# Re-timed step schedule: split projection copies into their own items, direct SBUF-to-SBUF shift rows, staggered weight waits, and new slots for mask, drain, divide, norm and pow

A Trainium2 kernel in raw Bass, reviewed for correctness before it was run.

## The reference

~~~python
import numpy as np
import jax
import jax.numpy as jnp
def _softmax(x, axis=-1):
    return jax.nn.softmax(x, axis=axis)
def _gelu(x):
    return jax.nn.gelu(x, approximate=True)
def _silu(x):
    return jax.nn.silu(x)
def _sigmoid(x):
    return jax.nn.sigmoid(x)
def _layernorm(x, axis=-1, eps=1e-05):
    m = jnp.mean(x, axis=axis, keepdims=True)
    v = jnp.var(x, axis=axis, keepdims=True)
    return (x - m) / jnp.sqrt(v + eps)
def _scatter_add(tgt, idx, src, axis=0):
    return tgt.at[idx].add(src)
def _segment_sum(src, seg, n):
    return jax.ops.segment_sum(src, seg, n)
kernel_name = 'mk_adj_resnorm_d1_adj_r2_a34b3f'
def setup_inputs(seed: int=0):
    np.random.seed(seed)
    _w = jnp.asarray
    def _rec_inputs():
        import jax
        import jax.numpy as jnp
        _gk = jax.random.key(seed)
        x = -0.000929 + 1 * jax.random.normal(jax.random.fold_in(_gk, 1), (8, 1024, 128), jnp.float32)
        _a = jax.random.bernoulli(jax.random.fold_in(_gk, 2), 0.015625, (8, 1024, 1024))
        adj = _a.astype(jnp.int32)
        return (x, adj)
    x, adj = _rec_inputs()
    def _L0_gnn_setup():
        import jax, jax.numpy as jnp
        import numpy as np
        B, N, E, H = (2, 1024, 128, 4)
        DK = E // H
        key = jax.random.key(seed)
        ks = jax.random.split(key, 7)
        xav = lambda k, shape, fan_in, fan_out: jax.random.uniform(k, shape, minval=-1.0, maxval=1.0, dtype=jnp.float32) * np.sqrt(6.0 / (fan_in + fan_out))
        return {'node_embeddings': jax.random.normal(ks[0], (B, N, E), dtype=jnp.float32), 'adjacency_matrices': jax.random.randint(ks[1], (B, N, N), 0, 2, dtype=jnp.int32), 'Wq': xav(ks[2], (H, E, DK), E, DK), 'Wk': xav(ks[3], (H, E, DK), E, DK), 'Wv': xav(ks[4], (H, E, DK), E, DK), 'Wo': xav(ks[5], (E, E), E, E), 'bo': jnp.zeros((E,), dtype=jnp.float32)}
    _L0_gnn_all = _L0_gnn_setup()
    _L0_gnn_in = {k: v for k, v in _L0_gnn_all.items() if k in ('Wq', 'Wk', 'Wv', 'Wo', 'bo')}
    del _L0_gnn_all
    return {'x': x, 'adj': adj, 'L0_gnn_Wq': _L0_gnn_in['Wq'], 'L0_gnn_Wk': _L0_gnn_in['Wk'], 'L0_gnn_Wv': _L0_gnn_in['Wv'], 'L0_gnn_Wo': _L0_gnn_in['Wo'], 'L0_gnn_bo': _L0_gnn_in['bo']}
def reference(x, adj, L0_gnn_Wq, L0_gnn_Wk, L0_gnn_Wv, L0_gnn_Wo, L0_gnn_bo):
    import jax
    import jax.numpy as jnp
    def _L0_gnn_ref(node_embeddings, adjacency_matrices, Wq, Wk, Wv, Wo, bo):
        import jax, jax.numpy as jnp
        import numpy as np
        B, N, E, H = (2, 1024, 128, 4)
        DK = E // H
        Q = jnp.einsum('bnd,hde->bhne', node_embeddings, Wq)
        K = jnp.einsum('bnd,hde->bhne', node_embeddings, Wk)
        V = jnp.einsum('bnd,hde->bhne', node_embeddings, Wv)
        scale = 1.0 / np.sqrt(DK).astype(np.float32)
        scores = jnp.einsum('bhne,bhme->bhnm', Q, K) * scale
        mask = adjacency_matrices[:, None, :, :] > 0
        scores = jnp.where(mask, scores, -jnp.inf)
        attn = jax.nn.softmax(scores, axis=-1)
        heads = jnp.einsum('bhnm,bhme->bhne', attn, V)
        concat = heads.transpose(0, 2, 1, 3).reshape(node_embeddings.shape[0], node_embeddings.shape[1], E)
        return concat @ Wo.T + bo
    x = _layernorm(x + _L0_gnn_ref(x, adj, L0_gnn_Wq, L0_gnn_Wk, L0_gnn_Wv, L0_gnn_Wo, L0_gnn_bo), axis=-1)
    return x
_drawn_inputs = setup_inputs
def setup_inputs(seed=0):
    import zlib
    import numpy as np
    out = dict(_drawn_inputs(seed))
    spreads = {'L0_gnn_bo': (0.0, 0.1)}
    factors = {}
    for name, (base, spread) in spreads.items():
        noise = np.random.default_rng([zlib.crc32(name.encode()), seed]).standard_normal(out[name].shape)
        drawn = base * np.exp(spread * noise) if base else spread * noise
        out[name] = jnp.asarray(drawn.astype(out[name].dtype))
    for name, factor in factors.items():
        out[name] = (out[name] * factor).astype(out[name].dtype)
    return out
~~~

## The kernel before

This version passed the check below.

~~~python
from contextlib import ExitStack
import concourse.bass as bass
from concourse import mybir
F32 = mybir.dt.float32
F32R = mybir.dt.float32r
BF16 = mybir.dt.bfloat16
I32 = mybir.dt.int32
ALU = mybir.AluOpType
ACT = mybir.ActivationFunctionType
P = 128
MASKED = -1e30
LOWEST = -1e20
EPS = 1e-5
def build_kernel(nc, x, x_cols, adj, wq, wk, wv, wo_t, bo, out):
    B, N, E = x.shape
    H = wq.shape[1] // 32
    DK = E // H
    SCALE = float(DK) ** -0.5
    HALF = 512
    STEPS = B * N // HALF
    NB = HALF // P
    MT = N // P
    TILES = MT * H
    SUMMED = 4
    RING = 4
    SHIFT_ROW = 3 * DK
    STACK_DMAS = 3 * H * 2
    ADDS = (SUMMED - 1) * (MT // SUMMED)
    assert (E, H, DK, N) == (128, 4, 32, 1024)
    adj_blocks = adj.rearrange("b (t p) m -> (b t) p m", p=P)
    x_steps = x.rearrange("b (t c p) e -> (b t) p c e", p=P, c=NB)
    out_steps = out.rearrange("b (t c p) e -> (b t) p c e", p=P, c=NB)
    def order(s):
        after = {j: [] for j in range(TILES)}
        if s < STEPS - 1:
            for i in range(NB * H):
                after[i * 25 // (NB * H)].append(("max", i // H, i % H))
            after[27].append(("shift",))
        if s % 2 == 0 and s < STEPS - 2:
            after[4].append(("q",))
            after[7].append(("k",))
            after[12].append(("v",))
        if s < STEPS - 2:
            after[0].append(("adj", 2))
            for c in range(NB):
                after[4 + 6 * c].append(("mask", 2, c))
        for i in range(MT // SUMMED):
            for g in range(i * SUMMED + 1, i * SUMMED + SUMMED):
                after[H * g + H - 1].append(("add", g))
        after[25].append(("denoms", s, 0))
        if s >= 1:
            after[4].append(("drain", 0))
            after[9].append(("denoms", s - 1, 1))
            after[10].append(("drain", 1))
            for c in range(NB):
                after[11 + 2 * c].append(("recip", c))
            after[18].append(("divide",))
            after[26].append(("project",))
            after[29].append(("pow",))
        if s >= 2:
            after[6].append(("norm", 2))
        items = []
        for j in range(TILES):
            items.append(("scores", j))
            if j % H == H - 1:
                g = j // H - 1
                if g >= 0:
                    items.append(("values", s, g))
                elif s >= 1:
                    items.append(("values", s - 1, MT - 1))
            items += after[j]
        return items
    JOBS = ("max", "shift", "q", "k", "v", "project")
    BEFORE = ([("q",), ("k",), ("v",), ("adj", 1)] + [("mask", 1, c) for c in range(NB)] + [("adj", 2)]
              + [("max", c, h) for c in range(NB) for h in range(H)] + [("mask", 2, c) for c in range(NB)]
              + [("shift",)])
    AFTER = ([("values", STEPS - 1, MT - 1), ("drain", 0), ("norm", 2), ("denoms", STEPS - 1, 1), ("drain", 1)]
             + [("recip", c) for c in range(NB)] + [("divide",), ("project",), ("pow",), ("norm", 1)])
    def jobs_in(items):
        return sum(i[0] in JOBS for i in items)
    first_job = {-1: 0, 0: jobs_in(BEFORE)}
    for s in range(STEPS):
        first_job[s + 1] = first_job[s] + jobs_in(order(s))
    LOOP = 3
    PER = first_job[6] - first_job[2]
    assert PER == first_job[10] - first_job[6] == first_job[14] - first_job[10] and PER % 2 == 0
    shift_dram = nc.dram_tensor("shift_dram", (H * NB, P), F32, kind="Internal").ap()
    with ExitStack() as ctx:
        def sb(name, shape, dt):
            return ctx.enter_context(nc.sbuf_tensor(name, shape, dt))
        def sem(name):
            return ctx.enter_context(nc.semaphore(name))
        ident = sb("ident", [P, P], F32)
        ident_bf = sb("ident_bf", [P, P], BF16)
        ones = sb("ones", [P, DK], F32)
        wq_sb = sb("wq_sb", [P, P], F32)
        wk_sb = sb("wk_sb", [P, P], F32)
        wv_sb = sb("wv_sb", [P, P], F32)
        wo_sb = sb("wo_sb", [P, P], F32)
        bo_sb = sb("bo_sb", [P, E], F32)
        minus_half = sb("minus_half", [P, NB], F32)
        adj_in = sb("adj_in", [P, 2, N], I32)
        mask = sb("mask", [P, 4, NB, N], BF16)
        x_t = sb("x_t", [P, N], F32)
        q_hi = sb("q_hi", [P, N], F32R)
        q_lo = sb("q_lo", [P, N], F32R)
        k_hi = sb("k_hi", [P, N], F32R)
        k_lo = sb("k_lo", [P, N], F32R)
        q_stack = [sb(f"q_stack{i}", [SHIFT_ROW + 1, 2, H, HALF], F32R) for i in range(2)]
        k_stack = [sb(f"k_stack{i}", [SHIFT_ROW + 1, H, N], F32R) for i in range(2)]
        values = [sb(f"values{i}", [P, MT, P], F32) for i in range(2)]
        masked_scores = sb("masked_scores", [P, 2, N], BF16)
        row_max = sb("row_max", [P, H, NB], F32)
        shift_t = sb("shift_t", [H * NB, P], F32R)
        probs = sb("probs", [P, RING, H, HALF], F32)
        prob_sums = sb("prob_sums", [P, MT // SUMMED, H, HALF], F32)
        heads_sum = sb("heads_sum", [P, HALF], F32)
        denoms = sb("denoms", [P, HALF], F32)
        recips = sb("recips", [P, HALF], F32)
        concat = sb("concat", [P, HALF], F32)
        x_res = sb("x_res", [P, NB, E], F32)
        res_bias = sb("res_bias", [P, NB, E], F32)
        y = sb("y", [P, NB, E], F32)
        stats = sb("stats", [P, NB, 6], F32)
        moments = sb("moments", [P, NB, 2], F32)
        var_eps = sb("var_eps", [P, NB], F32)
        rstd = sb("rstd", [P, NB], F32)
        y_norm = sb("y_norm", [P, 2, NB, E], F32)
        job = [ctx.enter_context(nc.psum_tensor(f"job{i}", [P, N], F32)) for i in range(2)]
        scores = [ctx.enter_context(nc.psum_tensor(f"scores{i}", [P, HALF], F32)) for i in range(2)]
        heads_acc = ctx.enter_context(nc.psum_tensor("heads_acc", [P, HALF], F32))
        denom_acc = ctx.enter_context(nc.psum_tensor("denom_acc", [P, HALF], F32))
        weights_loaded = sem("weights_loaded")
        x_loaded = sem("x_loaded")
        res_loaded = sem("res_loaded")
        adj_loaded = [sem(f"adj_loaded{i}") for i in range(2)]
        stacks_loaded = sem("stacks_loaded")
        shift_out = sem("shift_out")
        shift_loaded = sem("shift_loaded")
        stored = [sem(f"stored{i}") for i in range(2)]
        sums_added = sem("sums_added")
        denoms_done = sem("denoms_done")
        fills = sem("fills")
        consts = sem("consts")
        masks_made = sem("masks_made")
        job_full = [sem(f"job_full{i}") for i in range(2)]
        job_free = [sem(f"job_free{i}") for i in range(2)]
        scores_ready = sem("scores_ready")
        probs_ready = sem("probs_ready")
        values_done = sem("values_done")
        hi_ready = sem("hi_ready")
        v_ready = sem("v_ready")
        lo_ready = sem("lo_ready")
        shift_t_ready = sem("shift_t_ready")
        drained = sem("drained")
        recips_ready = sem("recips_ready")
        res_bias_ready = sem("res_bias_ready")
        concat_ready = sem("concat_ready")
        stats_ready = sem("stats_ready")
        moments_ready = sem("moments_ready")
        var_ready = sem("var_ready")
        rstd_ready = sem("rstd_ready")
        norm_ready = sem("norm_ready")
        waited = sem("waited")
        block = ctx.enter_context(nc.Block())
        def count(turn, s, per, more=0):
            n = max(per * s + more, 0)
            return n if isinstance(turn, int) else turn * (4 * per) + n
        def graphs(turn, s, per, more=0):
            n = max(per * (s // 2) + more, 0)
            return n if isinstance(turn, int) else turn * (2 * per) + n
        def settle(eng, turn):
            if not isinstance(turn, int):
                eng.sem_inc(waited, 1)
        def uses(turn, n):
            return n // 2 if isinstance(turn, int) else turn * (PER // 2) + n // 2
        def run(eng, part):
            def items(turn, s, listed):
                n = first_job[s]
                for item in listed:
                    part(turn, s, item, n)
                    n += item[0] in JOBS
            items(0, -1, BEFORE)
            for s in range(2):
                items(0, s, order(s))
            with eng.Fori(0, LOOP) as turn:
                for s in range(2, 6):
                    items(turn, s, order(s))
            for s in range(4 * LOOP + 2, STEPS):
                items(0, s, order(s))
            items(0, STEPS, AFTER)
        @block.sync
        def _(sp):
            sp.dma_start(x_t[:], x_cols[0]).then_inc(x_loaded, 16)
            sp.dma_start(wq_sb[:], wq).then_inc(weights_loaded, 16)
            sp.dma_start(wk_sb[:], wk).then_inc(weights_loaded, 16)
            sp.dma_start(wv_sb[:], wv).then_inc(weights_loaded, 16)
            sp.dma_start(wo_sb[:], wo_t).then_inc(weights_loaded, 16)
            sp.dma_start(bo_sb[:], bo.partition_broadcast(P)).then_inc(weights_loaded, 16)
            def stacks(turn, s, which):
                hi, lo = (q_hi, q_lo) if which == "q" else (k_hi, k_lo)
                par = ((s + 2) // 2) % 2
                sp.wait_ge(lo_ready, graphs(turn, s + 2, 2, 1 if which == "q" else 2))
                settle(sp, turn)
                if s >= 1:
                    sp.wait_ge(scores_ready, count(turn, s, TILES))
                    settle(sp, turn)
                for row, part in enumerate((hi, lo, hi) if which == "q" else (hi, hi, lo)):
                    for h in range(H):
                        src = part[DK * h:DK * h + DK, :].bitcast(F32)
                        if which == "q":
                            dst = q_stack[par][DK * row:DK * row + DK, :, h, :].bitcast(F32)
                            src = src.rearrange("p (t n) -> p t n", t=2)
                        else:
                            dst = k_stack[par][DK * row:DK * row + DK, h, :].bitcast(F32)
                        sp.dma_start(dst, src).then_inc(stacks_loaded, 16)
            def part(turn, s, item, n):
                if item == ("scores", 0) and s % 2 == 0 and s < STEPS - 2:
                    sp.wait_ge(v_ready, graphs(turn, s + 2, 1))
                    settle(sp, turn)
                    sp.dma_start(x_t[:], x_cols[graphs(turn, s + 2, 1)]).then_inc(x_loaded, 16)
                if item[0] in "qk":
                    stacks(turn, s if s >= 0 else -2, item[0])
                if item[0] == "adj":
                    to = s + item[1]
                    for c in range(2):
                        if to > 0:
                            sp.wait_ge(masks_made, count(turn, to, NB, c - 1))
                            settle(sp, turn)
                        sp.dma_start(adj_in[:, c, :], adj_blocks[count(turn, to, NB, c)]).then_inc(adj_loaded[c], 16)
                if item[0] == "mask" and item[2] < 2:
                    to, c = s + item[1], item[2]
                    sp.wait_ge(masks_made, count(turn, to, NB, c + 1))
                    settle(sp, turn)
                    sp.dma_start(adj_in[:, c, :], adj_blocks[count(turn, to, NB, c + 2)]).then_inc(adj_loaded[c], 16)
                if item[0] == "shift":
                    sp.wait_ge(shift_t_ready, count(turn, s + 1, 1, 1))
                    settle(sp, turn)
                    sp.dma_start(shift_dram, shift_t[:].bitcast(F32)).then_inc(shift_out, 16)
                    sp.wait_ge(shift_out, count(turn, s + 1, 16, 16))
                    settle(sp, turn)
                    dst = q_stack[((s + 1) // 2) % 2][SHIFT_ROW:SHIFT_ROW + 1, (s + 1) % 2, :, :]
                    sp.dma_start(dst.bitcast(F32).rearrange("p h n -> p (h n)"),
                                 shift_dram.rearrange("(o r) n -> o (r n)", o=1)).then_inc(shift_loaded, 16)
                if item == ("scores", 2):
                    sp.wait_ge(res_bias_ready, count(turn, s, 1))
                    settle(sp, turn)
                    sp.dma_start(x_res[:], x_steps[count(turn, s, 1)]).then_inc(res_loaded, 16)
                if item[0] == "norm":
                    d = item[1]
                    sp.wait_ge(norm_ready, count(turn, s - d, NB, NB))
                    k = (s - d) % 2
                    settle(sp, turn)
                    sp.dma_start(out_steps[count(turn, s - d, 1)], y_norm[:, k]).then_inc(stored[k], 16)
            run(sp, part)
            for k in range(2):
                sp.wait_ge(stored[k], 16 * STEPS // 2)
        @block.gpsimd
        def _(pool):
            for k, t in enumerate((ident, ident_bf)):
                nc.gpsimd.memset(t[:], 0.0).then_inc(consts, 1)
                pool.wait_ge(consts, 2 * k + 1)
                nc.gpsimd.affine_select(out=t[:], in_=t[:], compare_op=ALU.not_equal, fill=1.0, base=0,
                                        pattern=[[-1, P]], channel_multiplier=1).then_inc(consts, 1)
            def part(turn, s, item, n):
                if item[0] == "add":
                    g = item[1]
                    i, k = g // SUMMED, g % SUMMED
                    so_far = (SUMMED - 1) * i + k - 1
                    pool.wait_ge(probs_ready, count(turn, s, TILES, H * (g + 1)))
                    if k == 1:
                        pool.wait_ge(denoms_done, count(turn, s, 2, i - 1))
                        before = probs[:, (g - 1) % RING]
                    else:
                        pool.wait_ge(sums_added, count(turn, s, ADDS, so_far))
                        before = prob_sums[:, i]
                    nc.gpsimd.tensor_tensor(prob_sums[:, i].rearrange("p h n -> p (h n)"),
                                            before.rearrange("p h n -> p (h n)"),
                                            probs[:, g % RING].rearrange("p h n -> p (h n)"),
                                            ALU.add).then_inc(sums_added, 1)
                if item == ("drain", 0):
                    pool.wait_ge(res_loaded, count(turn, s, 16))
                    pool.wait_ge(weights_loaded, 16 * 5)
                    pool.wait_ge(moments_ready, count(turn, s - 1, NB))
                    nc.gpsimd.tensor_tensor(res_bias[:], x_res[:],
                                            bo_sb[:].unsqueeze(1).broadcast_to([P, NB, E]), ALU.add).then_inc(res_bias_ready, 1)
                if item[0] == "divide":
                    pool.wait_ge(recips_ready, count(turn, s, NB))
                    pool.wait_ge(drained, count(turn, s, 2))
                    nc.gpsimd.tensor_tensor(concat[:], heads_sum[:], recips[:], ALU.mult).then_inc(concat_ready, 1)
                if item[0] == "pow":
                    pool.wait_ge(moments_ready, count(turn, s, NB))
                    pool.wait_ge(norm_ready, count(turn, s - 1, NB))
                    settle(pool, turn)
                    nc.gpsimd.tensor_scalar(var_eps[:], moments[:, :, 1], EPS, None, ALU.add).then_inc(var_ready, 1)
                    pool.wait_ge(var_ready, count(turn, s, 1))
                    pool.wait_ge(fills, 4)
                    nc.gpsimd.tensor_tensor(rstd[:], var_eps[:], minus_half[:], ALU.pow).then_inc(rstd_ready, 1)
            run(pool, part)
        @block.tensor
        def _(pe):
            pe.wait_ge(fills, 4)
            pe.wait_ge(consts, 4)
            pe.wait_ge(weights_loaded, 16 * 5)
            def part(turn, s, item, n):
                kind = item[0]
                if kind == "scores":
                    mt, h = item[1] // H, item[1] % H
                    par, half = (s // 2) % 2, s % 2
                    t = item[1]
                    if t == 0:
                        pe.wait_ge(shift_loaded, count(turn, s, 16, 16))
                    pe.wait_ge(probs_ready, count(turn, s, TILES, t - 1))
                    bank = scores[t % 2]
                    nc.tensor.matmul(bank[:], k_stack[par][:, h, mt * P:mt * P + P], q_stack[par][:, half, h, :],
                                     start=True, stop=False, skip_group_check=True)
                    for c in range(NB):
                        last = nc.tensor.matmul(bank[:, c * P:c * P + P], mask[:, s % 4, c, mt * P:mt * P + P],
                                                ident_bf[:], start=False, stop=(c == NB - 1), skip_group_check=True)
                    last.then_inc(scores_ready, 1)
                if kind == "values":
                    at, g = item[1], item[2]
                    d = at - s
                    pe.wait_ge(probs_ready, count(turn, s, TILES, d * TILES + H * (g + 1)))
                    if g == 0:
                        pe.wait_ge(drained, count(turn, s, 2, -1))
                        pe.wait_ge(v_ready, graphs(turn, s - s % 2, 1, 1))
                    for h in range(H):
                        last = nc.tensor.matmul(heads_acc[DK * h:DK * h + DK, :],
                                                values[(at // 2) % 2][:, g, DK * h:DK * h + DK], probs[:, g % RING, h, :],
                                                start=(g == 0), stop=(g == MT - 1))
                    last.then_inc(values_done, 1)
                if kind == "denoms":
                    at, i = item[1:]
                    pe.wait_ge(sums_added, count(turn, at, ADDS, (SUMMED - 1) * (i + 1)))
                    if i == 0:
                        pe.wait_ge(drained, count(turn, s, 2))
                    for h in range(H):
                        last = nc.tensor.matmul(denom_acc[DK * h:DK * h + DK, :], ones[:], prob_sums[:, i, h, :],
                                                start=(i == 0), stop=(i == MT // SUMMED - 1))
                    last.then_inc(denoms_done, 1)
                if kind not in JOBS:
                    return
                slot = n % 2
                pe.wait_ge(job_free[slot], uses(turn, n))
                if kind == "max":
                    c, h = item[1:]
                    nxt = s + 1
                    if (c, h) == (0, 0) and nxt % 2 == 0:
                        pe.wait_ge(stacks_loaded, graphs(turn, nxt, 16 * STACK_DMAS, 16 * STACK_DMAS))
                    q_t, k_t = q_stack[(nxt // 2) % 2], k_stack[(nxt // 2) % 2]
                    for i in range(2):
                        last = nc.tensor.matmul(job[slot][:, i * HALF:i * HALF + HALF],
                                                q_t[0:SHIFT_ROW, nxt % 2, h, c * P:c * P + P],
                                                k_t[0:SHIFT_ROW, h, i * HALF:i * HALF + HALF], start=True, stop=True)
                elif kind == "shift":
                    pe.wait_ge(job_free[1 - slot], uses(turn, n + 1))
                    last = nc.tensor.transpose(job[slot][0:H * NB, 0:P], row_max[:], ident[:])
                elif kind in "qk":
                    if kind == "q":
                        pe.wait_ge(x_loaded, graphs(turn, s + 2 if s >= 0 else 0, 16, 16))
                    for i in range(2):
                        last = nc.tensor.matmul(job[slot][:, i * HALF:i * HALF + HALF], (wq_sb if kind == "q" else wk_sb)[:],
                                                x_t[:, i * HALF:i * HALF + HALF], start=True, stop=True)
                elif kind == "v":
                    for t in range(MT):
                        last = nc.tensor.matmul(job[slot][:, t * P:t * P + P], x_t[:, t * P:t * P + P], wv_sb[:],
                                                start=True, stop=True)
                elif kind == "project":
                    pe.wait_ge(concat_ready, count(turn, s, 1))
                    for c in range(NB):
                        last = nc.tensor.matmul(job[slot][:, c * E:c * E + E], concat[:, c * P:c * P + P], wo_sb[:],
                                                start=True, stop=True)
                last.then_inc(job_full[slot], 1)
            run(pe, part)
        @block.scalar
        def _(act):
            def adds_before(turn, s, groups):
                more, g = divmod(groups, MT)
                i, k = divmod(g, SUMMED)
                return count(turn, s + more, ADDS, (SUMMED - 1) * i + (0 if k == 0 else max(k - 1, 1)))
            def part(turn, s, item, n):
                kind, slot = item[0], n % 2
                if kind == "scores":
                    t = item[1]
                    act.wait_ge(scores_ready, count(turn, s, TILES, t + 1))
                    if t % H == 0:
                        act.wait_ge(values_done, count(turn, s, MT, t // H - RING + 1))
                        act.wait_ge(sums_added, adds_before(turn, s, t // H - RING + 1))
                    nc.scalar.activation(probs[:, (t // H) % RING, t % H, :], scores[t % 2][:], ACT.Exp,
                                         scale=SCALE).then_inc(probs_ready, 1)
                if item == ("drain", 0):
                    act.wait_ge(values_done, count(turn, s, MT))
                    act.wait_ge(concat_ready, count(turn, s, 1, -1))
                    nc.scalar.copy(heads_sum[:], heads_acc[:]).then_inc(drained, 1)
                if item == ("drain", 1):
                    act.wait_ge(denoms_done, count(turn, s, 2))
                    act.wait_ge(recips_ready, count(turn, s - 1, NB))
                    nc.scalar.copy(denoms[:], denom_acc[:]).then_inc(drained, 1)
                if kind in ("shift", "q", "k", "v"):
                    act.wait_ge(job_full[slot], uses(turn, n + 2))
                if kind == "shift":
                    act.wait_ge(shift_loaded, count(turn, s + 1, 16))
                    nc.scalar.mul(shift_t[:], job[slot][0:H * NB, 0:P], -1.0).then_inc(shift_t_ready, 1)
                if kind in "qk":
                    act.wait_ge(stacks_loaded, graphs(turn, s + 2 if s >= 0 else 0, 16 * STACK_DMAS))
                    nc.scalar.copy((q_hi if kind == "q" else k_hi)[:], job[slot][:]).then_inc(hi_ready, 1)
                if kind == "v":
                    if s >= 2:
                        act.wait_ge(values_done, count(turn, s, MT))
                    g = (s + 2) // 2 if s >= 0 else 0
                    nc.scalar.copy(values[g % 2][:].rearrange("p t e -> p (t e)"), job[slot][:]).then_inc(v_ready, 1)
                if kind in ("shift", "v"):
                    ready, per = {"shift": (shift_t_ready, count(turn, s + 1, 1, 1)),
                                  "v": (v_ready, graphs(turn, s + 2 if s >= 0 else 0, 1, 1))}[kind]
                    act.wait_ge(ready, per)
                    act.sem_inc(job_free[slot], 1)
            run(act, part)
        @block.vector
        def _(dve):
            nc.vector.memset(ones[:], 1.0).then_inc(fills, 1)
            nc.vector.memset(minus_half[:], -0.5).then_inc(fills, 1)
            for i in range(2):
                nc.vector.memset(k_stack[i][SHIFT_ROW:SHIFT_ROW + 1].bitcast(F32), 1.0).then_inc(fills, 1)
            def part(turn, s, item, n):
                kind, slot = item[0], n % 2
                if kind in ("max", "project"):
                    dve.wait_ge(job_full[slot], uses(turn, n + 2))
                if kind == "max":
                    c, h = item[1:]
                    dve.wait_ge(masks_made, count(turn, s + 1, NB, c + 1))
                    settle(dve, turn)
                    nc.vector.tensor_tensor_reduce(out=masked_scores[:, slot, :], in0=job[slot][:],
                                                   in1=mask[:, (s + 1) % 4, c, :], scale=1.0, scalar=LOWEST,
                                                   op0=ALU.add, op1=ALU.max,
                                                   accum_out=row_max[:, h, c:c + 1]).then_inc(job_free[slot], 1)
                if kind in "qk":
                    g_hi = graphs(turn, s + 2 if s >= 0 else 0, 2, 1 if kind == "q" else 2)
                    dve.wait_ge(hi_ready, g_hi)
                    hi, lo = (q_hi, q_lo) if kind == "q" else (k_hi, k_lo)
                    nc.vector.tensor_tensor(lo[:], job[slot][:], hi[:].bitcast(F32), ALU.subtract).then_inc(lo_ready, 1)
                    dve.wait_ge(lo_ready, g_hi)
                    dve.sem_inc(job_free[slot], 1)
                if kind == "recip":
                    c = item[1]
                    dve.wait_ge(drained, count(turn, s, 2))
                    if c == 0:
                        dve.wait_ge(concat_ready, count(turn, s, 1, -1))
                    nc.vector.reciprocal(recips[:, c * P:c * P + P], denoms[:, c * P:c * P + P]).then_inc(recips_ready, 1)
                if kind == "project":
                    dve.wait_ge(res_bias_ready, count(turn, s, 1))
                    nc.vector.tensor_tensor(y[:], job[slot][:, 0:NB * E].rearrange("p (c e) -> p c e", c=NB),
                                            res_bias[:], ALU.add).then_inc(job_free[slot], 1)
                    dve.wait_ge(job_free[slot], uses(turn, n + 2))
                    for c in range(NB):
                        nc.vector.bn_stats(stats[:, c, :], y[:, c, :]).then_inc(stats_ready, 1)
                    for c in range(NB):
                        dve.wait_ge(stats_ready, count(turn, s - 1, NB, c + 1))
                        settle(dve, turn)
                        nc.vector.bn_aggr(moments[:, c, :], stats[:, c, :]).then_inc(moments_ready, 1)
                if kind == "mask":
                    to, c = s + item[1], item[2]
                    dve.wait_ge(adj_loaded[c % 2], count(turn, to, 32, 16 * (c // 2 + 1)))
                    if to >= 4:
                        dve.wait_ge(scores_ready, count(turn, to - 3, TILES))
                    nc.vector.tensor_scalar(mask[:, to % 4, c, :], adj_in[:, c % 2, :], 0, MASKED,
                                            ALU.is_le, ALU.mult).then_inc(masks_made, 1)
                if kind == "norm":
                    d = item[1]
                    dve.wait_ge(rstd_ready, count(turn, s - d, 1, 1))
                    if s - d >= 2:
                        dve.wait_ge(stored[(s - d) % 2], stores(turn, s - d))
                    for c in range(NB):
                        nc.vector.tensor_scalar(y_norm[:, (s - d) % 2, c, :], y[:, c, :], moments[:, c, 0:1],
                                                rstd[:, c:c + 1], ALU.subtract, ALU.mult).then_inc(norm_ready, 1)
            def stores(turn, to):
                n = 16 * (to // 2)
                return n if isinstance(turn, int) else turn * 32 + n
            run(dve, part)
def kernel(x, adj, L0_gnn_Wq, L0_gnn_Wk, L0_gnn_Wv, L0_gnn_Wo, L0_gnn_bo):
    import numpy as np
    import concourse.bacc as bacc
    from concourse.bass_utils import run_bass_kernel_spmd
    def heads_last(w):
        return np.ascontiguousarray(np.transpose(np.asarray(w), (1, 0, 2)).reshape(w.shape[1], -1))
    arrays = {
        "x": np.ascontiguousarray(x),
        "x_cols": np.ascontiguousarray(np.transpose(np.asarray(x), (0, 2, 1))),
        "adj": np.ascontiguousarray(adj),
        "wq": heads_last(L0_gnn_Wq),
        "wk": heads_last(L0_gnn_Wk),
        "wv": heads_last(L0_gnn_Wv),
        "wo_t": np.ascontiguousarray(np.asarray(L0_gnn_Wo).T),
        "bo": np.ascontiguousarray(L0_gnn_bo),
    }
    nc = bacc.Bacc("TRN2", target_bir_lowering=False, num_devices=1)
    args = [nc.dram_tensor(name, a.shape, mybir.dt.from_np(a.dtype), kind="ExternalInput").ap()
            for name, a in arrays.items()]
    out = nc.dram_tensor("out", x.shape, F32, kind="ExternalOutput").ap()
    build_kernel(nc, *args, out)
    r = run_bass_kernel_spmd(nc, [arrays], core_ids=[0])
    return r.results[0]["out"]
~~~

## The change

The change spreads each step's work more evenly over its 32 score tiles, so that ScalarE and VectorE do not stall on a PSUM job that TensorE has only just issued. The q, k, v and shift jobs get separate "copy" and "low" items one or two tiles later, and the mask, drain, reciprocal, norm and pow items move to match. The shift is transposed head by head into a [4, 512] layout, so four SBUF-to-SBUF DMAs fill the query stack's last row without a DRAM round trip. Start-up is shortened by waiting first only for wq and wk and by issuing the first k stack from the ScalarE queue.

~~~diff
--- before.py
+++ after.py
@@ -31,35 +31,38 @@
     x_steps = x.rearrange("b (t c p) e -> (b t) p c e", p=P, c=NB)
     out_steps = out.rearrange("b (t c p) e -> (b t) p c e", p=P, c=NB)
     def order(s):
         after = {j: [] for j in range(TILES)}
+        if s % 2 == 0 and s < STEPS - 2:
+            for kind, j in (("q", 6), ("k", 10), ("v", 14)):
+                after[j].append((kind,))
+                after[j + 1].append(("copy", kind))
+                if kind != "v":
+                    after[j + 2].append(("low", kind))
         if s < STEPS - 1:
             for i in range(NB * H):
-                after[i * 25 // (NB * H)].append(("max", i // H, i % H))
-            after[27].append(("shift",))
-        if s % 2 == 0 and s < STEPS - 2:
-            after[4].append(("q",))
-            after[7].append(("k",))
-            after[12].append(("v",))
+                after[1 + i * 23 // (NB * H)].append(("max", i // H, i % H))
+            after[24].append(("shift",))
+            after[25].append(("copy", "shift"))
         if s < STEPS - 2:
             after[0].append(("adj", 2))
-            for c in range(NB):
-                after[4 + 6 * c].append(("mask", 2, c))
+            for c, j in enumerate((9, 15, 25, 27)):
+                after[j].append(("mask", 2, c))
         for i in range(MT // SUMMED):
             for g in range(i * SUMMED + 1, i * SUMMED + SUMMED):
                 after[H * g + H - 1].append(("add", g))
-        after[25].append(("denoms", s, 0))
+        after[26].append(("denoms", s, 0))
         if s >= 1:
-            after[4].append(("drain", 0))
+            after[5].append(("drain", 0))
             after[9].append(("denoms", s - 1, 1))
-            after[10].append(("drain", 1))
+            after[11].append(("drain", 1))
             for c in range(NB):
-                after[11 + 2 * c].append(("recip", c))
-            after[18].append(("divide",))
+                after[12 + 2 * c].append(("recip", c))
+            after[19].append(("divide",))
             after[26].append(("project",))
-            after[29].append(("pow",))
+            after[30].append(("pow",))
         if s >= 2:
-            after[6].append(("norm", 2))
+            after[29].append(("norm", 2))
         items = []
         for j in range(TILES):
             items.append(("scores", j))
             if j % H == H - 1:
@@ -70,11 +73,12 @@
                     items.append(("values", s - 1, MT - 1))
             items += after[j]
         return items
     JOBS = ("max", "shift", "q", "k", "v", "project")
-    BEFORE = ([("q",), ("k",), ("v",), ("adj", 1)] + [("mask", 1, c) for c in range(NB)] + [("adj", 2)]
-              + [("max", c, h) for c in range(NB) for h in range(H)] + [("mask", 2, c) for c in range(NB)]
-              + [("shift",)])
+    BEFORE = ([("adj", 1), ("q",), ("copy", "q"), ("k",), ("copy", "k"), ("low", "q"), ("low", "k"), ("v",), ("copy", "v")]
+              + [("mask", 1, c) for c in range(NB)] + [("adj", 2)]
+              + [("max", c, h) for c in range(NB) for h in range(H)] + [("shift",), ("copy", "shift")]
+              + [("mask", 2, c) for c in range(NB)])
     AFTER = ([("values", STEPS - 1, MT - 1), ("drain", 0), ("norm", 2), ("denoms", STEPS - 1, 1), ("drain", 1)]
              + [("recip", c) for c in range(NB)] + [("divide",), ("project",), ("pow",), ("norm", 1)])
     def jobs_in(items):
         return sum(i[0] in JOBS for i in items)
@@ -83,9 +87,8 @@
         first_job[s + 1] = first_job[s] + jobs_in(order(s))
     LOOP = 3
     PER = first_job[6] - first_job[2]
     assert PER == first_job[10] - first_job[6] == first_job[14] - first_job[10] and PER % 2 == 0
-    shift_dram = nc.dram_tensor("shift_dram", (H * NB, P), F32, kind="Internal").ap()
     with ExitStack() as ctx:
         def sb(name, shape, dt):
             return ctx.enter_context(nc.sbuf_tensor(name, shape, dt))
         def sem(name):
@@ -110,9 +113,9 @@
         k_stack = [sb(f"k_stack{i}", [SHIFT_ROW + 1, H, N], F32R) for i in range(2)]
         values = [sb(f"values{i}", [P, MT, P], F32) for i in range(2)]
         masked_scores = sb("masked_scores", [P, 2, N], BF16)
         row_max = sb("row_max", [P, H, NB], F32)
-        shift_t = sb("shift_t", [H * NB, P], F32R)
+        shift_t = sb("shift_t", [NB, H * P], F32R)
         probs = sb("probs", [P, RING, H, HALF], F32)
         prob_sums = sb("prob_sums", [P, MT // SUMMED, H, HALF], F32)
         heads_sum = sb("heads_sum", [P, HALF], F32)
         denoms = sb("denoms", [P, HALF], F32)
@@ -129,14 +132,14 @@
         job = [ctx.enter_context(nc.psum_tensor(f"job{i}", [P, N], F32)) for i in range(2)]
         scores = [ctx.enter_context(nc.psum_tensor(f"scores{i}", [P, HALF], F32)) for i in range(2)]
         heads_acc = ctx.enter_context(nc.psum_tensor("heads_acc", [P, HALF], F32))
         denom_acc = ctx.enter_context(nc.psum_tensor("denom_acc", [P, HALF], F32))
+        qk_weights_loaded = sem("qk_weights_loaded")
         weights_loaded = sem("weights_loaded")
         x_loaded = sem("x_loaded")
         res_loaded = sem("res_loaded")
         adj_loaded = [sem(f"adj_loaded{i}") for i in range(2)]
         stacks_loaded = sem("stacks_loaded")
-        shift_out = sem("shift_out")
         shift_loaded = sem("shift_loaded")
         stored = [sem(f"stored{i}") for i in range(2)]
         sums_added = sem("sums_added")
         denoms_done = sem("denoms_done")
@@ -175,11 +178,13 @@
         def uses(turn, n):
             return n // 2 if isinstance(turn, int) else turn * (PER // 2) + n // 2
         def run(eng, part):
             def items(turn, s, listed):
-                n = first_job[s]
+                n, of = first_job[s], {}
                 for item in listed:
-                    part(turn, s, item, n)
+                    if item[0] in JOBS:
+                        of[item[0]] = n
+                    part(turn, s, item, of[item[1]] if item[0] in ("copy", "low") else n)
                     n += item[0] in JOBS
             items(0, -1, BEFORE)
             for s in range(2):
                 items(0, s, order(s))
@@ -188,40 +193,40 @@
                     items(turn, s, order(s))
             for s in range(4 * LOOP + 2, STEPS):
                 items(0, s, order(s))
             items(0, STEPS, AFTER)
+        def fill_stack(eng, turn, s, which):
+            to = s + 2 if s >= 0 else 0
+            hi, lo = (q_hi, q_lo) if which == "q" else (k_hi, k_lo)
+            eng.wait_ge(lo_ready, graphs(turn, to, 2, 1 if which == "q" else 2))
+            settle(eng, turn)
+            if s >= 1:
+                eng.wait_ge(scores_ready, count(turn, s, TILES))
+                settle(eng, turn)
+            for h in range(H):
+                for row, part in enumerate((hi, lo, hi) if which == "q" else (hi, hi, lo)):
+                    src = part[DK * h:DK * h + DK, :].bitcast(F32)
+                    if which == "q":
+                        dst = q_stack[(to // 2) % 2][DK * row:DK * row + DK, :, h, :].bitcast(F32)
+                        src = src.rearrange("p (t n) -> p t n", t=2)
+                    else:
+                        dst = k_stack[(to // 2) % 2][DK * row:DK * row + DK, h, :].bitcast(F32)
+                    eng.dma_start(dst, src).then_inc(stacks_loaded, 16)
         @block.sync
         def _(sp):
             sp.dma_start(x_t[:], x_cols[0]).then_inc(x_loaded, 16)
-            sp.dma_start(wq_sb[:], wq).then_inc(weights_loaded, 16)
-            sp.dma_start(wk_sb[:], wk).then_inc(weights_loaded, 16)
+            sp.dma_start(wq_sb[:], wq).then_inc(qk_weights_loaded, 16)
+            sp.dma_start(wk_sb[:], wk).then_inc(qk_weights_loaded, 16)
             sp.dma_start(wv_sb[:], wv).then_inc(weights_loaded, 16)
             sp.dma_start(wo_sb[:], wo_t).then_inc(weights_loaded, 16)
             sp.dma_start(bo_sb[:], bo.partition_broadcast(P)).then_inc(weights_loaded, 16)
-            def stacks(turn, s, which):
-                hi, lo = (q_hi, q_lo) if which == "q" else (k_hi, k_lo)
-                par = ((s + 2) // 2) % 2
-                sp.wait_ge(lo_ready, graphs(turn, s + 2, 2, 1 if which == "q" else 2))
-                settle(sp, turn)
-                if s >= 1:
-                    sp.wait_ge(scores_ready, count(turn, s, TILES))
-                    settle(sp, turn)
-                for row, part in enumerate((hi, lo, hi) if which == "q" else (hi, hi, lo)):
-                    for h in range(H):
-                        src = part[DK * h:DK * h + DK, :].bitcast(F32)
-                        if which == "q":
-                            dst = q_stack[par][DK * row:DK * row + DK, :, h, :].bitcast(F32)
-                            src = src.rearrange("p (t n) -> p t n", t=2)
-                        else:
-                            dst = k_stack[par][DK * row:DK * row + DK, h, :].bitcast(F32)
-                        sp.dma_start(dst, src).then_inc(stacks_loaded, 16)
             def part(turn, s, item, n):
                 if item == ("scores", 0) and s % 2 == 0 and s < STEPS - 2:
                     sp.wait_ge(v_ready, graphs(turn, s + 2, 1))
                     settle(sp, turn)
                     sp.dma_start(x_t[:], x_cols[graphs(turn, s + 2, 1)]).then_inc(x_loaded, 16)
-                if item[0] in "qk":
-                    stacks(turn, s if s >= 0 else -2, item[0])
+                if item[0] == "low" and (item[1] == "q" or s >= 0):
+                    fill_stack(sp, turn, s, item[1])
                 if item[0] == "adj":
                     to = s + item[1]
                     for c in range(2):
                         if to > 0:
@@ -232,17 +237,15 @@
                     to, c = s + item[1], item[2]
                     sp.wait_ge(masks_made, count(turn, to, NB, c + 1))
                     settle(sp, turn)
                     sp.dma_start(adj_in[:, c, :], adj_blocks[count(turn, to, NB, c + 2)]).then_inc(adj_loaded[c], 16)
-                if item[0] == "shift":
+                if item == ("copy", "shift"):
                     sp.wait_ge(shift_t_ready, count(turn, s + 1, 1, 1))
                     settle(sp, turn)
-                    sp.dma_start(shift_dram, shift_t[:].bitcast(F32)).then_inc(shift_out, 16)
-                    sp.wait_ge(shift_out, count(turn, s + 1, 16, 16))
-                    settle(sp, turn)
-                    dst = q_stack[((s + 1) // 2) % 2][SHIFT_ROW:SHIFT_ROW + 1, (s + 1) % 2, :, :]
-                    sp.dma_start(dst.bitcast(F32).rearrange("p h n -> p (h n)"),
-                                 shift_dram.rearrange("(o r) n -> o (r n)", o=1)).then_inc(shift_loaded, 16)
+                    for c in range(NB):
+                        dst = q_stack[((s + 1) // 2) % 2][SHIFT_ROW:SHIFT_ROW + 1, (s + 1) % 2, :, c * P:c * P + P]
+                        sp.dma_start(dst.bitcast(F32), shift_t[c:c + 1, :].bitcast(F32)
+                                     .rearrange("p (h n) -> p h n", h=H)).then_inc(shift_loaded, 16)
                 if item == ("scores", 2):
                     sp.wait_ge(res_bias_ready, count(turn, s, 1))
                     settle(sp, turn)
                     sp.dma_start(x_res[:], x_steps[count(turn, s, 1)]).then_inc(res_loaded, 16)
@@ -279,9 +282,9 @@
                                             probs[:, g % RING].rearrange("p h n -> p (h n)"),
                                             ALU.add).then_inc(sums_added, 1)
                 if item == ("drain", 0):
                     pool.wait_ge(res_loaded, count(turn, s, 16))
-                    pool.wait_ge(weights_loaded, 16 * 5)
+                    pool.wait_ge(weights_loaded, 48)
                     pool.wait_ge(moments_ready, count(turn, s - 1, NB))
                     nc.gpsimd.tensor_tensor(res_bias[:], x_res[:],
                                             bo_sb[:].unsqueeze(1).broadcast_to([P, NB, E]), ALU.add).then_inc(res_bias_ready, 1)
                 if item[0] == "divide":
@@ -298,19 +301,17 @@
                     nc.gpsimd.tensor_tensor(rstd[:], var_eps[:], minus_half[:], ALU.pow).then_inc(rstd_ready, 1)
             run(pool, part)
         @block.tensor
         def _(pe):
-            pe.wait_ge(fills, 4)
-            pe.wait_ge(consts, 4)
-            pe.wait_ge(weights_loaded, 16 * 5)
+            pe.wait_ge(qk_weights_loaded, 32)
             def part(turn, s, item, n):
                 kind = item[0]
                 if kind == "scores":
                     mt, h = item[1] // H, item[1] % H
                     par, half = (s // 2) % 2, s % 2
                     t = item[1]
                     if t == 0:
-                        pe.wait_ge(shift_loaded, count(turn, s, 16, 16))
+                        pe.wait_ge(shift_loaded, count(turn, s, 16 * NB, 16 * NB))
                     pe.wait_ge(probs_ready, count(turn, s, TILES, t - 1))
                     bank = scores[t % 2]
                     nc.tensor.matmul(bank[:], k_stack[par][:, h, mt * P:mt * P + P], q_stack[par][:, half, h, :],
                                      start=True, stop=False, skip_group_check=True)
@@ -354,16 +355,21 @@
                                                 q_t[0:SHIFT_ROW, nxt % 2, h, c * P:c * P + P],
                                                 k_t[0:SHIFT_ROW, h, i * HALF:i * HALF + HALF], start=True, stop=True)
                 elif kind == "shift":
                     pe.wait_ge(job_free[1 - slot], uses(turn, n + 1))
-                    last = nc.tensor.transpose(job[slot][0:H * NB, 0:P], row_max[:], ident[:])
+                    for h in range(H):
+                        last = nc.tensor.transpose(job[slot][0:NB, h * P:h * P + P], row_max[:, h, :], ident[:])
                 elif kind in "qk":
                     if kind == "q":
                         pe.wait_ge(x_loaded, graphs(turn, s + 2 if s >= 0 else 0, 16, 16))
                     for i in range(2):
                         last = nc.tensor.matmul(job[slot][:, i * HALF:i * HALF + HALF], (wq_sb if kind == "q" else wk_sb)[:],
                                                 x_t[:, i * HALF:i * HALF + HALF], start=True, stop=True)
                 elif kind == "v":
+                    if s == -1:
+                        pe.wait_ge(weights_loaded, 48)
+                        pe.wait_ge(fills, 4)
+                        pe.wait_ge(consts, 4)
                     for t in range(MT):
                         last = nc.tensor.matmul(job[slot][:, t * P:t * P + P], x_t[:, t * P:t * P + P], wv_sb[:],
                                                 start=True, stop=True)
                 elif kind == "project":
@@ -396,26 +402,29 @@
                 if item == ("drain", 1):
                     act.wait_ge(denoms_done, count(turn, s, 2))
                     act.wait_ge(recips_ready, count(turn, s - 1, NB))
                     nc.scalar.copy(denoms[:], denom_acc[:]).then_inc(drained, 1)
-                if kind in ("shift", "q", "k", "v"):
+                if kind == "copy":
+                    what = item[1]
                     act.wait_ge(job_full[slot], uses(turn, n + 2))
-                if kind == "shift":
-                    act.wait_ge(shift_loaded, count(turn, s + 1, 16))
-                    nc.scalar.mul(shift_t[:], job[slot][0:H * NB, 0:P], -1.0).then_inc(shift_t_ready, 1)
-                if kind in "qk":
-                    act.wait_ge(stacks_loaded, graphs(turn, s + 2 if s >= 0 else 0, 16 * STACK_DMAS))
-                    nc.scalar.copy((q_hi if kind == "q" else k_hi)[:], job[slot][:]).then_inc(hi_ready, 1)
-                if kind == "v":
-                    if s >= 2:
-                        act.wait_ge(values_done, count(turn, s, MT))
-                    g = (s + 2) // 2 if s >= 0 else 0
-                    nc.scalar.copy(values[g % 2][:].rearrange("p t e -> p (t e)"), job[slot][:]).then_inc(v_ready, 1)
-                if kind in ("shift", "v"):
-                    ready, per = {"shift": (shift_t_ready, count(turn, s + 1, 1, 1)),
-                                  "v": (v_ready, graphs(turn, s + 2 if s >= 0 else 0, 1, 1))}[kind]
-                    act.wait_ge(ready, per)
-                    act.sem_inc(job_free[slot], 1)
+                    to = s + 2 if s >= 0 else 0
+                    if what == "shift":
+                        act.wait_ge(shift_loaded, count(turn, s + 1, 16 * NB))
+                        nc.scalar.mul(shift_t[:], job[slot][0:NB, 0:H * P], -1.0).then_inc(shift_t_ready, 1)
+                        act.wait_ge(shift_t_ready, count(turn, s + 1, 1, 1))
+                        act.sem_inc(job_free[slot], 1)
+                    elif what == "v":
+                        if s >= 2:
+                            act.wait_ge(values_done, count(turn, s, MT))
+                        nc.scalar.copy(values[(to // 2) % 2][:].rearrange("p t e -> p (t e)"),
+                                       job[slot][:]).then_inc(v_ready, 1)
+                        act.wait_ge(v_ready, graphs(turn, to, 1, 1))
+                        act.sem_inc(job_free[slot], 1)
+                    else:
+                        act.wait_ge(stacks_loaded, graphs(turn, to, 16 * STACK_DMAS))
+                        nc.scalar.copy((q_hi if what == "q" else k_hi)[:], job[slot][:]).then_inc(hi_ready, 1)
+                if item == ("low", "k") and s == -1:
+                    fill_stack(act, turn, s, "k")
             run(act, part)
         @block.vector
         def _(dve):
             nc.vector.memset(ones[:], 1.0).then_inc(fills, 1)
@@ -433,12 +442,12 @@
                     nc.vector.tensor_tensor_reduce(out=masked_scores[:, slot, :], in0=job[slot][:],
                                                    in1=mask[:, (s + 1) % 4, c, :], scale=1.0, scalar=LOWEST,
                                                    op0=ALU.add, op1=ALU.max,
                                                    accum_out=row_max[:, h, c:c + 1]).then_inc(job_free[slot], 1)
-                if kind in "qk":
-                    g_hi = graphs(turn, s + 2 if s >= 0 else 0, 2, 1 if kind == "q" else 2)
+                if kind == "low":
+                    g_hi = graphs(turn, s + 2 if s >= 0 else 0, 2, 1 if item[1] == "q" else 2)
                     dve.wait_ge(hi_ready, g_hi)
-                    hi, lo = (q_hi, q_lo) if kind == "q" else (k_hi, k_lo)
+                    hi, lo = (q_hi, q_lo) if item[1] == "q" else (k_hi, k_lo)
                     nc.vector.tensor_tensor(lo[:], job[slot][:], hi[:].bitcast(F32), ALU.subtract).then_inc(lo_ready, 1)
                     dve.wait_ge(lo_ready, g_hi)
                     dve.sem_inc(job_free[slot], 1)
                 if kind == "recip":
~~~

## The check

The check is the build for the chip, then a run in the instruction-level simulator with its race detector on. The run must end, and the outputs must be finite and agree with the reference within bounds. The ways it can end:

A. it passes
B. a data race: two accesses to the same memory (SBUF, PSUM or DRAM) that nothing orders, a PSUM bank conflict among them
C. a semaphore race: a wait that different increments can meet, or an increment or clear that is not ordered with a wait and can change what the wait sees
D. deadlock or hang: instructions wait on each other for ever, whether the build finds the cycle, the simulator stops, or the run times out
E. NaN or inf turns up in an output or on the way
F. wrong values: finite, but they differ from the reference by more than the check allows
G. a read of memory that was never written or still holds another tile's data, or an access out of bounds
H. the build refuses the kernel: no space, an operand or instruction that the hardware rules do not allow, or a check of the builder such as low-precision accumulation
I. the chip stops the program with an error

## The review, before the run

**Least trusted place: `after[29].append(("norm", 2))`.** `y`, `moments` and `rstd` are single buffers.
- At step s, `project` (slot 26) writes `y` and `moments` for tile s-1.
- `pow` (slot 30) then writes `rstd` for tile s-1, and `("norm", 2)` normalises tile s-2.
- The norm used to sit at slot 6, before `project` overwrote its inputs. VectorE now runs `project` at 26, the last mask at 27 and the norm at 29.

At s=2, `project` replaces tile 0's `y` and `moments` with tile 1's. The norm then combines tile 1's `y` and mean with tile 0's `rstd`, and `out_steps[0]` receives the result. Tiles 0 to 13 are all wrong in this way. Only the `AFTER` norms keep the right order.

**Ordering of that read.** The norm waits only on `dve.wait_ge(rstd_ready, count(turn, s - d, 1, 1))`, which is s-1, and sometimes on `stored`.
- The value s-1 comes from `pow` of step s-1, which saw `moments_ready` at 4(s-1). The `bn_aggr` writes of step s raise it to 4s.
- VectorE waits for nothing that implies 4s before reading `moments[:, c, 0:1]`. The mask at 27 waits on `adj_loaded` and older scores, neither of which implies it.
- In the old order, `rstd_ready` covered this dependence.

The Trainium skill's VectorE page says that program order and the drain do not make a same-engine read-after-write safe. The kernel guards such reads elsewhere: `stats_ready` before `bn_aggr`, `job_free` before `bn_stats`, and `masks_made` before `max` even when the mask is a whole step old. This read is now unguarded, so the detector should report it at s=2, before outputs are compared. If same-engine order satisfies the detector, the values are still wrong.

**Checked and found safe**
- Other `y`/`moments` reuse: `pow` waits for `norm_ready` and `var_ready`, and the next divide, project and `y` write follow it.
- Job slots: steps 2 to 5 have 21+18+21+18 = 78 jobs, so `PER // 2` is 39 and parity holds. `of` gives copy and low items their job's n.
- q job: q and max 4 are issued at tile 6, the copy at 7, the low at 8. The next job on q's slot, max 5, follows the low in VectorE order. k and v work the same way, with no cycle.
- Shift: `job_free[1 - slot]` covers all earlier maxes. `shift_t[c, h*128+p]` maps to row 96, head h, column c*128+p.
- `shift_loaded` rises by 64 per step. Scores wait for 64(s+1) and the copy for 64(s+1) from earlier shifts; both match.
- Stacks: 12 DMAs each from SP and ScalarE give 384 at start. Readers wait for the full total, and reuse waits for `scores_ready`.
- Weights: `qk_weights_loaded` reaches 32 and `weights_loaded` 48. `fills` and `consts` are awaited at the first v, before ones, ident or k-stack row 96 is read.
- Masks: adj chunks 2 and 3 load after masks 0 and 1, and `masks_made` keeps its order.
- Drains: `drained` is 2s-1 then 2s. The values, denoms and recip waits still match.
- Norm and pow: `pow` at s needs norms up to s-2, and the norm needs `pow` at s-1, so there is no deadlock.
- SBUF: about 212,600 bytes per partition against about 212,992 usable. It is tight because `shift_t` grew by 1,536, but it fits with small padding.
- PSUM: the four transposes write 4 x 512 fp32, one bank.
- Numerics: the softmax arithmetic is unchanged.

Chances: A 2%, B 62%, C 2%, D 2%, E 1%, F 27%, G 1%, H 3%, I 0%.

Forecast: B

## The result

The version failed with a data race.

~~~text
RaceCondition: Single-core race (core 0)
READ(moments) without proper synchronization with prior op WRITE(moments) which is DVE instruction #180, but this READ is only synchronized with DVE instructions through #179.
Prior Instruction I-5486 : DVE BNStatsAggregate out=[dt.float32@moments_set:[[8, 128], [1, 2]]] in=[dt.float32@stats_set:[[24, 128], [1, 6]]]  update:S[moments_ready]++1
Current Instruction I-5506 : DVE TensorScalarPtr wait:S[rstd_ready]>=R[DVE_tmp_5414] out=[dt.float32@y_norm_set:[[1024, 128], [1, 128]]] in=[dt.float32@y_set:[[512, 128], [1, 128]], dt.float32@moments_set:[[8, 128], [1, 1]], dt.float32@rstd_set:[[4, 128], [1, 1]]] op0=AluOpType.subtract reverse0=False op1=AluOpType.mult reverse1=False apply_transpose=False is_tensor_scalar_addr=False is_scalar_tensor_tensor=False is_tensor_tensor_scan=False negate_second_output=False  update:S[norm_ready]++1
~~~

## The repair

A later version passed the same check. Against the failing version:

~~~diff
--- before.py
+++ after.py
@@ -61,7 +61,7 @@
             after[26].append(("project",))
             after[30].append(("pow",))
         if s >= 2:
-            after[29].append(("norm", 2))
+            after[3].append(("norm", 2))
         items = []
         for j in range(TILES):
             items.append(("scores", j))
~~~

## Why

**The fault.** `y`, `moments` and `rstd` are single buffers, so the norm of one tile must run before the project of the next. The change moved `after[6].append(("norm", 2))` to `after[29].append(("norm", 2))` and left `after[26].append(("project",))` in place.

In step s, project handles tile s-1 and `("norm", 2)` handles tile s-2. VectorE runs its items in listed order. With the norm at 6 it read tile s-2's statistics before project replaced them. At 29 it reads after project has written tile s-1's `y` and `moments`.

**The message.** The prior write is `BNStatsAggregate`, the `bn_aggr` of project, which increments `moments_ready`. The current read is the norm's `tensor_scalar`, which takes `moments[:, c, 0:1]` and waits on `rstd_ready`.

- The norm waits for `count(turn, s - d, 1, 1)`, which is s-1. That increment comes from the pow of step s-1.
- That pow waited for `moments_ready` at 4(s-1). The four `bn_aggr` of step s take it from 4(s-1) to 4s, and no VectorE wait before the norm implies any of them.
- At most the mask at 27 lies between project and norm. It waits on `adj_loaded` and on scores up to step s-2.

The last `bn_aggr` waits for all four `bn_stats`. This fits "only synchronized with DVE instructions through #179" if #180 is the first `bn_aggr`. The write to `y` is not reported because `dve.wait_ge(job_free[slot], uses(turn, n + 2))` already orders it before the norm.

**Values.** By the code, the norm would also mix tile s-1's `y` and mean with tile s-2's `rstd`. The rstd is still the old one because the pow of step s waits for `norm_ready` at 4(s-1), which needs this very norm. The run stopped at the race, so no output was compared.

**The repair.** The only changed line is `after[3].append(("norm", 2))`. The norm again runs before project. Its wait for s-1 on `rstd_ready` now covers the latest `bn_aggr`, because the pow that raised it had waited for all of step s-1's `bn_aggr`. The `y`, mean and `rstd` then belong to one tile.

This is a cure, and the passing check includes the outputs. Adding a wait for `moments_ready` at 4s to the norm at 29 should remove this report but keep the wrong tile (not run).

The rest of the change stays as it was in the passing version. That covers the split copies, the shift DMAs, the weight waits, the mask, drain, recip and divide slots, and pow at 30. None of it caused this failure.

**Not settled.** The wait value is a register, so the read is inside the `Fori` body. Its only wait is on `rstd_ready`, without `stored`, which suggests body step 2 or 3. The message gives neither the step nor the turn, and nothing explains how the tool numbers DVE instructions.

## On a chip

By the code, a chip would give wrong outputs for tiles 0 to 13, because each would be normalised from the next tile's `y` and mean. The missing wait is a lesser danger: the Trainium skill's VectorE page measured stale same-engine reads without a semaphore but also found that one intervening Vector instruction removed them, and here three or more other Vector instructions (`bn_aggr`, norm and, up to step 13, a mask) intervene. No run on a chip is shown.

## The review in hindsight

The review named the cause, the instruction pair and the letter. The deciding step was to list VectorE's order after the move: "VectorE now runs `project` at 26, the last mask at 27 and the norm at 29." It then found that the value s-1 on `rstd_ready` reaches back only to `moments_ready` at 4(s-1), while step s raises it to 4s. That is the unsynchronised write in the message.

It also separated the two effects, a race on `moments` and the wrong tile's data, and chose the letter by which one the check meets first.

The message does not confirm one claim: "the detector should report it at s=2". Step 2 is the earliest possible place, but the message does not name the step. The review also did not say that `y` is already ordered by the `job_free` wait, which is why `y` is not the operand reported.

## What to carry to other kernels

When a schedule change moves a consumer, list each engine's new item order and check every single-buffered tile between the old and new place of the move, including those whose writer did not move. A wait that was enough before can point at an older producer after the move, so recompute which write its value actually covers. If a read has slipped past the next overwrite, restore the order rather than add a wait, because a wait orders the accesses but still delivers the wrong tile.
